# A change to a kernel

A Trainium2 kernel in raw Bass. Each change is traced through the code before it is run; then its result is given, and at the end why.

## The inputs

From the reference program:

~~~python
kernel_name = 'mk_decoder_preln_d1_seqx_r8_92eac3'
~~~

The reference program's inputs, by name, type and shape:

~~~text
x: float32 [16, 256, 128]
ctx_1024: float32 [16, 64, 128]
mask_BxSxS2_ik1: int32 [16, 256, 64]
L0_attn_W_q: float32 [128, 128]
L0_attn_W_k: float32 [128, 128]
L0_attn_W_v: float32 [128, 128]
L0_attn_W_out: float32 [128, 128]
L0_xattn_Wq: float32 [1024, 128]
L0_xattn_bq: float32 [1024]
L0_xattn_Wk: float32 [1024, 128]
L0_xattn_bk: float32 [1024]
L0_xattn_Wv: float32 [1024, 128]
L0_xattn_bv: float32 [1024]
L0_xattn_Wo: float32 [128, 1024]
L0_xattn_bo: float32 [128]
L0_ffn_w_router: float32 [8, 128]
L0_ffn_w1: float32 [8, 512, 128]
L0_ffn_b1: float32 [8, 512]
L0_ffn_w2: float32 [8, 128, 512]
L0_ffn_b2: float32 [8, 128]
~~~

## The kernel

This version passes the check below. Parts that the changes do not touch are left out, as marked.

~~~python
from contextlib import ExitStack
import concourse.bass as bass
import concourse.mybir as mybir
import numpy as np
F32, F32R, BF16 = mybir.dt.float32, mybir.dt.float32r, mybir.dt.bfloat16
I32, U32 = mybir.dt.int32, mybir.dt.uint32
ALU, ACT, AX = mybir.AluOpType, mybir.ActivationFunctionType, mybir.AxisListType
P = 128
NB, S, D = 16, 256, 128
ST = S // P
NH, DK = 16, 8
T2, DX = 64, 64
NX = 16
NPAIR = NX // 2
NE, FF = 8, 512
# ... lines 16 to 22 left out
MASKED = -1e20
SCALE_A, SCALE_B = DK ** -0.5, DX ** -0.5
# ... lines 25 to 27 left out
GROUPS = (10, 6)
FIRST = tuple(sum(GROUPS[:g]) for g in range(len(GROUPS)))
# ... lines 30 to 32 left out
NT = tuple((n * 2 * S - NE) // TN + NE for n in GROUPS)
TILE0 = tuple(sum(NT[:g]) for g in range(len(GROUPS) + 1))
TILES = [(g, i) for g in range(len(GROUPS)) for i in range(NT[g])]
TMAX = max(NT)
BESIDE = {11: 3, 12: 4, 13: 4, 14: 5, 15: 5}
NW = 4
WARM = {"turn_x2": {j: 8 for j in range(5, 11)}, "rank": {j: 8 for j in range(0, 5)}, "turn_p": {j: 8 for j in range(0, 11)}}
LATE = sum(BESIDE.values())
NL = 2 * NW
AHEAD = NL - 2
NX_IN = 5
COMBINED = {}
COMBINED_LATE = {30: 0, 31: 1, 32: 2, 33: 3, 34: 4, 35: 5, 36: 6, 38: 7, 40: 8, 42: 9}
SPLIT = {j: (j,) for j in range(NE)}
UNITS = {j: (2 * j + 6, 2 * j + 7) for j in range(-1, 5)}
EVENTS = (
    "const_p const_v const_k_ones const_ones const_ident_b query_side const_query fold_ps fold_hi fold_lo spread vec_ps vec_rows turn_vec_ps "
    "wqk_split ctx_split b2_parts vecs bv_cols ubias_ps ubias key_ps key_kept val_ps val_dve "
    "tri estride "
    "rstd_a xn turn_x xt xt_hi xt_lo qk_ps part0 rest part1 part2 "
    "v_ps v_cols max_ps max_a turn_max neg2 max_kept key_sc probs pv "
    "mask a_hi a_lo "
    "o_cols turn_o rec_a attn turn_attn attn_t proj x2 x2_bo rstd_2 rstd_3 xn2 turn_x2 x2t_hi x2t_lo "
    "xs_ps masked max_b sub_b exp_b sum_b p_b turn_p p_t p_t_act xo_ps x3 xn3 turn_x3 x3t "
    "route logits gate_2 chosen rank base slot "
    "neg_step rec_step w1_split zero_at table_step y_slot_step y_slot slot_step choose_step gate_step any_step moments_a moments_2 moments_3 "
    "w1_late turn_s xs_hi xs_lo up gelu down y combine_0 combine "
).split()
LOADS = (
    "wqk xk_xq xb ctx xv_xo wv_wo bo_wr_b2 w1 w1_out b2_out a_out_0 a_out_1 u_out_0 u_out_1 x parts_out stacks_0 stacks_1 max_rows a_in "
    "mask_in u_in scatter zero tile_0 tile_1 tile_2 tile_3 late_0 late_1 late_2 late_3 y_out_0 y_out_1 gather_0 gather_1 out "
).split()
class Waits:
    def __init__(self, eng, sem):
        self.eng, self.sem, self.passed = eng, sem, {}
    def wait_ge(self, event, count):
        if count > self.passed.get(event, 0):
            self.passed[event] = count
            self.eng.wait_ge(self.sem[event], count)
class Ring:
    def __init__(self, space, freed):
        self.space, self.freed, self.user, self.place = space, freed, {}, {}
        self.order = list(range(len(space)))
# ... lines 76 to 92 left out
    def at(self, kind, *at):
        return self.place[(kind, *at)]
def f32(ap):
    return ap.bitcast(F32)
def build(nc, x, ctx_t, mask, attn_w, xq, xk, xv, xo, xbias, bo, w_router, w1, w2, b2, out):
    with ExitStack() as stack:
        program(nc, stack, x, ctx_t, mask, attn_w, xq, xk, xv, xo, xbias, bo, w_router, w1, w2, b2, out)
def program(nc, stack, x, ctx_t, mask, attn_w, xq, xk, xv, xo, xbias, bo, w_router, w1, w2, b2, out):
    def sb(name, shape, dt=F32):
        return stack.enter_context(nc.sbuf_tensor(name, shape, dt))
# ... lines 103 to 106 left out
    a_all = dram("a_all", [NB, P, NX * T2], F32)
    u_all = dram("u_all", [NB, P, NPAIR * D], F32)
# ... lines 109 to 131 left out
    max_parts, max_rest = sb("max_parts", [P, ST, NPIECE, NH], BF16), sb("max_rest", [P, ST, NH])
    max_rows = sb("max_rows", [NPIECE * NH, S], BF16)
    probs = [sb(f"probs{n}", [P, 4, S]) for n in range(NPROB)]
    o_cols, rec_a, attn = sb("o_cols", [P, 4, S]), sb("rec_a", [P, ST, NH]), sb("attn", [P, ST, NH, DK])
    attn_t = sb("attn_t", [P, S])
    x2, xn2 = sb("x2", [P, ST, D]), sb("xn2", [P, ST, D])
    x2_bo = [sb(f"x2_bo_{n}", [P, ST, D]) for n in range(2)]
    x2t_hi, x2t_lo = sb("x2t_hi", [P, S], F32R), sb("x2t_lo", [P, S], F32R)
    stats_b, moments_b = sb("stats_b", [P, 2, ST, 6]), sb("moments_b", [P, 2, ST, 2])
    rstd_b = sb("rstd_b", [P, 2, ST])
    buffer0, buffer1 = sb("buffer0", [P, 4, 1024]), sb("buffer1", [P, 4, 1024])
    a_b, u_b = buffer0[:, 0, :], buffer0[:, 1, :].rearrange("p (q d) -> p q d", d=D)
    s_b = buffer1[:, 0:2, :].rearrange("p m (h t) -> p m h t", h=NX)
    p_t = buffer1[:, 2:4, :].rearrange("p a n -> p (a n)").rearrange("p (q s) -> p q s", q=NPAIR)
    a_hi, a_lo = sb("a_hi", [P, NX * T2], F32R), sb("a_lo", [P, NX * T2], F32R)
    mask_i, mask_neg, any_b = sb("mask_i", [P, ST, T2], I32), sb("mask_neg", [P, ST, T2]), sb("any_b", [P, ST])
    max_b, rec_b = sb("max_b", [P, ST, NX]), sb("rec_b", [P, ST, NX])
    xn3, x3t = [sb(f"xn3_{n}", [P, ST, D]) for n in range(2)], sb("x3t", [P, S])
    logits, top_v = sb("logits", [P, ST, NE]), sb("top_v", [P, ST, NE])
    top_i = sb("top_i", [P, ST, NE], U32)
    gate, gates = sb("gate", [P, 2, ST]), sb("gates", [P, NB, 2, ST])
    one_hot = sb("one_hot", [P, NB, ST, 2, NE], BF16)
    earlier, ones_b = sb("earlier", [P, P], BF16), sb("ones_b", [P, P], BF16)
    pos, base, sel = sb("pos", [P, ST, NE]), sb("base", [P, NE]), sb("sel", [P, ST, 2, NE])
    slot_f, slots = sb("slot_f", [P, NB, ST * 2]), sb("slots", [P, NB, ST * 2], U32)
    estride = sb("estride", [P, len(GROUPS), NE])
    tri, iota_t, iota_ti = sb("tri", [P, NE, NE]), sb("iota_t", [P, TMAX]), sb("iota_ti", [P, TMAX], I32)
    count, tiles_i = sb("count", [P, NE], I32), sb("tiles_i", [P, NE], I32)
    tiles, before_p, before = sb("tiles", [P, NE]), sb("before_p", [P, NE, NE]), sb("before", [P, NE])
    ge, skipped_p = sb("ge", [P, TMAX, NE]), sb("skipped_p", [P, TMAX, NE])
    expert_f, skipped, x_at_f = sb("expert_f", [P, TMAX]), sb("skipped", [P, TMAX]), sb("x_at_f", [P, TMAX])
    table = [sb(f"table_{g}", [1, 2, NT[g]], I32) for g in range(len(GROUPS))]
    zero_at = [sb(f"zero_at_{g}", [1, NE], I32) for g in range(len(GROUPS))]
    moved, y_slot_f = sb("moved", [P, NE]), sb("y_slot_f", [P, max(GROUPS) * ST * 2])
    moved_p, y_slots = sb("moved_p", [P, max(GROUPS) * ST * 2, NE]), sb("y_slots", [P, NB, ST * 2], U32)
    nothing = sb("nothing", [P, TN // P, D])
    b2p = [sb(f"b2p_{n}", [NPIECE, D], BF16) for n in range(NW)]
    setup_or_hidden, ctx_r = sb("setup_or_hidden", [P, 4 * 1024 + 16]), sb("ctx_r", [P, 2 * NB * T2], F32R)
    taken = 0
    def part_of(shared, size):
        nonlocal taken
        taken += size
# ... lines 174 to 184 left out
    ctx = part_of(setup_or_hidden, NB * T2)
    taken = 0
    ctx_hi, ctx_lo = part_of(ctx_r, NB * T2), part_of(ctx_r, NB * T2)
    x3_all = fold_w[:, :].rearrange("p (b m d) -> p b m d", b=NB, m=ST)
# ... lines 189 to 209 left out
    sem = {n: nc.alloc_semaphore(n) for n in EVENTS}
    sem.update({n: nc.alloc_semaphore(f"dma_{n}") for n in LOADS})
    def inside(b):
        return 0 <= b < NB
    def first_of(b):
        return b in FIRST
    def last_of(b):
        return b + 1 in FIRST or b + 1 == NB
# ... lines 218 to 229 left out
    def tile_at(j, k):
        before_it = sum(BESIDE.get(i, 0) for i in range(j))
        return before_it + k if k < BESIDE.get(j, 0) else None
    big = Ring([big0, big1, sums], {
# ... lines 234 to 239 left out
        "xs": lambda b, m: [("masked", 2 * b + m + 1)],
        "up": lambda t: [("gelu", t + 1)],
        "sums": lambda b: [("o_cols", b + 1)],
    })
    small = Ring([small0, small1], {
        "vec": lambda: [("vec_rows", 1)],
        "turn_vec": lambda: [("vecs", 1)],
        "turn_x": lambda b: [("xt_lo", b + 1)],
        "qk": lambda b: [("rest", b + 1)],
        "v": lambda b: [("v_cols", b + 1)],
        "turn_max": lambda b: [("max_kept", b + 1)],
        "turn_o": lambda b, m: [("attn", 2 * b + m + 1)],
        "turn_attn": lambda b: [("attn_t", b + 1)],
        "proj": lambda b: [("x2", b + 1)],
        "turn_x2": lambda b: [("x2t_lo", b + 1)],
        "turn_p": lambda b, k: [(("p_t_act", "p_t")[k % 2], 2 * b + k // 2 + 1)],
        "xo": lambda b: [("x3", b + 1)],
        "turn_x3": lambda b: [("x3t", b + 1)],
        "route": lambda b: [("logits", b + 1)],
        "rank": lambda b: [("base", b + 1)],
        "turn_s": lambda t: [("xs_lo", t + 1)],
        "down": lambda t: [("y", t + 1)],
    })
    def tensor_program(eng):
        pe = Waits(eng, sem)
        def three_passes(out, w_hi, w_lo, x_hi, x_lo, start=True):
            eng.matmul(out, w_hi, x_hi, start=start, stop=False)
            eng.matmul(out, w_hi, x_lo, start=False, stop=False)
            return eng.matmul(out, w_lo, x_hi, start=False, stop=True)
        def for_scores(b, m):
            return big.at("xs", b, m) if ("xs", b, m) in big.place else big.take(pe, "xs", b, m)
        def warm(b, step):
            if not inside(b) or b - 1 not in WARM[step]:
                return
            ps = for_scores(b, 0)
            for _ in range(WARM[step][b - 1]):
                eng.matmul(ps[:, 0:2 * P], wqk_hi[:, 0, :], wqk_hi[:, :, :].rearrange("p c n -> p (c n)"),
                           start=True, stop=True)
# ... lines 278 to 347 left out
        def values(b):
            if not inside(b):
                return
            pe.wait_ge("wv_wo", 16)
            pe.wait_ge("xt", b + 1)
            ps = small.take(pe, "v", b)
            for m in range(ST):
                last = eng.matmul(ps[:, m * P:(m + 1) * P], xt[b % 2][:, m * P:(m + 1) * P], wv_wo[:, 0, :],
                                  start=True, stop=True)
            last.then_inc(sem["v_ps"], 1)
# ... lines 358 to 500 left out
        def route(b):
# ... lines 502 to 505 left out
            ps = small.take(pe, "route", b)
# ... lines 507 to 509 left out
            last.then_inc(sem["route"], 1)
        def rank(b):
# ... lines 512 to 515 left out
            pe.wait_ge("chosen", b + 1)
            ps = small.take(pe, "rank", b)
            steps = [(0, earlier, 0), (1, ones_b, 0), (1, earlier, 1), (2, ones_b, 0), (2, ones_b, 1)]
            for n, (to, w, m) in enumerate(steps):
                for k in range(2):
                    last = eng.matmul(ps[:, to * NE:(to + 1) * NE], w[:, :], one_hot[:, b, m, k, :],
                                      start=(k == 0 and (n == 0 or steps[n - 1][0] != to)),
                                      stop=(k == 1 and (n + 1 == len(steps) or steps[n + 1][0] != to)))
            last.then_inc(sem["rank"], 1)
        def down(t):
            if t is None:
                return
            pe.wait_ge("gelu", t + 1)
            ps = small.take(pe, "down", t)
            for m in range(TN // P):
                eng.matmul(ps[:, m * D:(m + 1) * D], ones_b[0:NPIECE, :], b2_of(t), start=True, stop=False)
                for f in range(FB):
# ... lines 533 to 539 stand in the diff
            max_scores(a - 1 + 1, 5)
            times_v(a - 1, 7)
            max_scores(a - 1 + 1, 6)
            if j == -4:
                fold(0, fxk, fxq)
                fold(1, fxk, fxq)
            values(a - 1 + 1)
            turn_o(bb)
            turn_s(t[0])
            max_scores(a - 1 + 1, 7)
            if j == -2:
                for n in range(4):
                    key_side(n)
                    value_side(n)
            turn_x3(d - 1)
            turn_s(t[1])
            turn_attn(bb)
# ... lines 557 to 560 left out
            project(bb)
# ... lines 562 to 565 left out
            route(c)
# ... lines 567 to 576 left out
            warm(bb, "turn_x2")
            turn_x2(bb)
            down(t[1])
            warm(bb, "rank")
            rank(c)
            warm(bb, "turn_p")
# ... lines 583 to 585 left out
            cross_scores(bb, 0)
# ... lines 587 to 589 left out
            cross_scores(bb + 1 - 1, 1)
# ... lines 591 to 620 left out
        first = sum(BESIDE.values())
        turn_s(first)
        for t in range(first, len(TILES)):
            if t + 1 < len(TILES):
# ... lines 625 to 628 left out
        down(len(TILES) - 1)
    def scalar_program(eng):
# ... lines 631 to 747 left out
        def exp_b(b, m):
# ... lines 749 to 751 left out
            eng.activation(s_b[:, m, :, :], s_b[:, m, :, :], ACT.Exp, scale=SCALE_B).then_inc(sem["exp_b"], 1)
        def keep_x3t(b):
            if not inside(b):
                return
            ac.wait_ge("route", b)
# ... lines 757 to 772 left out
            for f in range(FB):
                last = eng.activation(hidden[t % 2][:, f, :], ps[:, f * TN:(f + 1) * TN], ACT.Gelu,
                                      bias=w2_of(t)[:, FB * D + f:FB * D + f + 1])
            last.then_inc(sem["gelu"], 1)
        def keep_y(t):
            if t is None:
                return
            g, i = TILES[t]
            ac.wait_ge(f"y_out_{t % 2}", 16 * (t // 2))
            ac.wait_ge("down", t + 1)
            eng.activation(y[t % 2][:, :, :].rearrange("p m d -> p (m d)"), small.at("down", t)[:, 0:TN // P * D],
                           ACT.Copy).then_inc(sem["y"], 1)
            ac.wait_ge("y", t + 1)
            eng.dma_start(y_dram[g][i * TN:(i + 1) * TN, :].rearrange("(n p) d -> p n d", p=P),
                          y[t % 2][:, :, :]).then_inc(sem[f"y_out_{t % 2}"], 16)
# ... lines 788 to 794 stand in the diff
            keep_x3t(d - 1 + 1 - 1)
            if j == -2:
                for n in range(4):
                    key_keep(n)
            keep_s(t[1])
            keep_attn_t(bb)
            keep_a(bb - 1 + 1)
            for n in UNITS.get(j, ())[0:1]:
                key_keep(n)
            keep_max(a)
            keep_s(t[2])
            gelu(t[0])
            keep_s(t[3])
            gelu(t[1])
            keep_xt(l)
            apply_x2(bb)
            keep_y(t[0])
            keep_x2t(bb)
# ... lines 813 to 838 left out
            keep_o(bb + 1)
# ... lines 840 to 842 left out
            for b in COMBINED.get(j - 1, ()) if j < NB else ():
                store_out(b)
        first = sum(BESIDE.values())
        stored = [b for j in COMBINED if j + 1 >= NB for b in COMBINED[j]]
        keep_s(first)
        for t in range(first, len(TILES)):
            if t + 1 < len(TILES):
# ... lines 850 to 855 left out
            if t - 2 in COMBINED_LATE:
                store_out(COMBINED_LATE[t - 2])
        keep_y(len(TILES) - 1)
        for t in range(len(TILES) - 2, len(TILES)):
            if t in COMBINED_LATE:
                store_out(COMBINED_LATE[t])
    def vector_program(eng):
        ve = Waits(eng, sem)
        def constants():
# ... lines 865 to 882 left out
            eng.tensor_tensor(tri[:, :, :], iota8[:, :].unsqueeze(2).to_broadcast([P, NE, NE]),
                              iota8[:, :].unsqueeze(1).to_broadcast([P, NE, NE]), ALU.is_ge).then_inc(sem["tri"], 1)
            for g in range(len(GROUPS)):
                eng.tensor_scalar(estride[:, g, :], iota8[:, :], float(STRIDE[g]), None, ALU.mult).then_inc(
# ... lines 887 to 908 left out
        def query_side():
            ve.wait_ge("xk_xq", 32)
            eng.tensor_tensor(fxq[:, :, 0:D - 1], fxq[:, :, 0:D - 1],
                              fxq[:, :, D - 1:D].to_broadcast([P, NPAIR, D - 1]), ALU.subtract).then_inc(
# ... lines 913 to 916 left out
        def spread_biases():
# ... lines 918 to 923 left out
            eng.tensor_copy(bv_cols[:, :, :], xb[:, 2, :].unsqueeze(2).to_broadcast([P, NPAIR, P])).then_inc(
# ... lines 925 to 981 left out
            ve.wait_ge("neg2", b)
            ve.wait_ge("max_ps", 8 * b + u + 1)
            eng.tensor_reduce(max_a[:, m, h0:h0 + 4].rearrange("p (a half) -> p half a", half=2), big.at("max", b, u)[:, :].rearrange(
                "p (half a t) -> p half a t", half=2, a=2), AX.X, ALU.max).then_inc(sem["max_a"], 1)
        def split_max(b):
            if not inside(b):
                return
            ve.wait_ge("turn_max", b)
            ve.wait_ge("max_a", 8 * (b + 1))
            eng.tensor_scalar(max_parts[:, :, 0, :], max_a[:, :, :], -1.0, None, ALU.mult).then_inc(sem["neg_step"], 1)
            ve.wait_ge("neg_step", 3 * b + 1)
            eng.scalar_tensor_tensor(max_rest[:, :, :], max_a[:, :, :], -1.0, max_parts[:, :, 0, :], ALU.mult,
                                     ALU.subtract).then_inc(sem["neg_step"], 1)
            ve.wait_ge("neg_step", 3 * b + 2)
            eng.tensor_copy(max_parts[:, :, 1, :], max_rest[:, :, :]).then_inc(sem["neg_step"], 1)
# ... lines 997 to 1010 stand in the diff
            if not inside(b):
                return
            for m in range(ST):
                ve.wait_ge("turn_o", 2 * b + m + 1)
                cols = small.at("turn_o", b, m)[:, :].rearrange("p (h w) -> p h w", w=32)
                eng.reciprocal(rec_a[:, m, :], cols[:, :, DK]).then_inc(sem["rec_a"], 1)
                ve.wait_ge("rec_a", 2 * b + m + 1)
                eng.tensor_tensor(attn[:, m, :, :], cols[:, :, 0:DK],
                                  rec_a[:, m, :].unsqueeze(2).to_broadcast([P, NH, DK]), ALU.mult).then_inc(
                    sem["attn"], 1)
        def norm_b(src, k, b):
            ve.wait_ge("x2" if k == 0 else "x3", b + 1)
            for m in range(ST):
                last = eng.bn_stats(stats_b[:, k, m, :], src[:, m, :])
            last.then_inc(sem[f"moments_{k + 2}"], 1)
# ... lines 1026 to 1045 left out
        def masked(b, m):
# ... lines 1047 to 1049 left out
            ve.wait_ge("mask", b + 1)
# ... lines 1051 to 1053 left out
            eng.tensor_tensor(s_b[:, m, :, :], big.at("xs", b, m)[:, :].rearrange("p (h t) -> p h t", h=NX),
                              mask_neg[:, m, :].unsqueeze(1).to_broadcast([P, NX, T2]), ALU.add).then_inc(
                sem["masked"], 1)
            ve.wait_ge("masked", 2 * b + m + 1)
# ... lines 1058 to 1064 left out
        def invert_sums(b):
# ... lines 1066 to 1068 left out
            ve.wait_ge("any_step", b + 1)
            eng.reciprocal(rec_b[:, :, :], rec_b[:, :, :]).then_inc(sem["rec_step"], 1)
            ve.wait_ge("rec_step", 2 * b + 1)
            eng.scalar_tensor_tensor(rec_b[:, :, :], any_b[:, :].unsqueeze(2).to_broadcast([P, ST, NX]), 0.0,
                                     rec_b[:, :, :], ALU.is_equal, ALU.mult).then_inc(sem["rec_step"], 1)
# ... lines 1074 to 1079 left out
            eng.tensor_copy(p_t[:, q0:q0 + 4, m * P:(m + 1) * P],
                            small.at("turn_p", b, k)[:, :].rearrange("p (q s) -> p q s", q=4)).then_inc(sem["p_t"], 1)
        def cross_residual(b):
            if not inside(b):
                return
            ve.wait_ge("x2_bo", b + 1)
            ve.wait_ge("xo_ps", b + 1)
            ve.wait_ge("ubias_ps", 2)
            eng.tensor_tensor(x3_all[:, b, :, :], small.at("xo", b)[:, 0:S].rearrange("p (m d) -> p m d", m=ST),
                              x2_bo[b % 2][:, :, :], ALU.add).then_inc(sem["x3"], 1)
            ve.wait_ge("rstd_3", 4 * b)
            norm_b(x3_all[:, b, :, :], 1, b)
        def choose(b):
            if not inside(b):
                return
            ve.wait_ge("gate_2", b)
            ve.wait_ge("chosen", b)
            ve.wait_ge("route", b + 1)
            eng.tensor_copy(logits[:, :, :].rearrange("p m e -> p (m e)"), small.at("route", b)[:, 0:ST * NE]).then_inc(
                sem["logits"], 1)
            ve.wait_ge("logits", b + 1)
            for m in range(ST):
                last = eng.max(top_v[:, m, :], logits[:, m, :])
            last.then_inc(sem["choose_step"], 1)
            ve.wait_ge("choose_step", 2 * b + 1)
            for m in range(ST):
                last = eng.max_index(top_i[:, m, :], top_v[:, m, :], logits[:, m, :])
            last.then_inc(sem["choose_step"], 1)
            ve.wait_ge("choose_step", 2 * b + 2)
            eng.tensor_tensor(one_hot[:, b, :, :, :], iota8[:, :].unsqueeze(1).unsqueeze(1).to_broadcast([P, ST, 2, NE]),
                              top_i[:, :, 0:2].unsqueeze(3).to_broadcast([P, ST, 2, NE]), ALU.is_equal).then_inc(
                sem["chosen"], 1)
        def give_slots(b):
            if not inside(b):
                return
            g = GROUP_OF[b]
            so_far = estride[:, g, :] if first_of(b) else base[:, :]
            if first_of(b) and g:
                ve.wait_ge("zero_at", g)
            ve.wait_ge("base", b)
            ve.wait_ge("rank", b + 1)
            ps = small.at("rank", b)
            eng.tensor_tensor(pos[:, :, :], ps[:, 0:ST * NE].rearrange("p (m e) -> p m e", m=ST),
                              so_far.unsqueeze(1).to_broadcast([P, ST, NE]), ALU.add).then_inc(sem["slot_step"], 1)
            ve.wait_ge("slot_step", 3 * b + 1)
            eng.tensor_tensor(base[:, :], ps[:, ST * NE:(ST + 1) * NE], so_far, ALU.add).then_inc(sem["base"], 1)
            eng.tensor_tensor(sel[:, :, :, :], one_hot[:, b, :, :, :],
                              pos[:, :, :].unsqueeze(2).to_broadcast([P, ST, 2, NE]), ALU.mult).then_inc(sem["slot_step"], 1)
            ve.wait_ge("slot_step", 3 * b + 2)
            eng.tensor_reduce(slot_f[:, b, :], sel[:, :, :, :].rearrange("p m k e -> p (m k) e"), AX.X,
                              ALU.add).then_inc(sem["slot_step"], 1)
            ve.wait_ge("slot_step", 3 * b + 3)
            eng.tensor_copy(slots[:, b, :], slot_f[:, b, :]).then_inc(sem["slot"], 1)
            if last_of(b):
                make_table(g)
        def make_table(g):
            n = NT[g]
            def by_tile(experts):
                return experts.unsqueeze(1).to_broadcast([P, n, NE])
            ve.wait_ge("base", FIRST[g] + GROUPS[g])
            eng.tensor_copy(zero_at[g][:, :], base[0:1, :]).then_inc(sem["zero_at"], 1)
            eng.scalar_tensor_tensor(count[:, :], base[:, :], float(TN - 1), estride[:, g, :], ALU.add,
                                     ALU.subtract).then_inc(sem["table_step"], 1)
            ve.wait_ge("table_step", 15 * g + 1)
            eng.tensor_scalar(tiles_i[:, :], count[:, :], TN.bit_length() - 1, None, ALU.logical_shift_right).then_inc(
                sem["table_step"], 1)
# ... lines 1146 to 1148 left out
            eng.tensor_tensor(before_p[:, :, :], tri[:, :, :], tiles[:, :].unsqueeze(1).to_broadcast([P, NE, NE]),
                              ALU.mult).then_inc(sem["table_step"], 1)
# ... lines 1151 to 1153 left out
            eng.tensor_tensor(ge[:, 0:n, :], iota_t[:, 0:n].unsqueeze(2).to_broadcast([P, n, NE]), by_tile(before[:, :]),
# ... lines 1155 to 1157 left out
            eng.tensor_tensor(skipped_p[:, 0:n, :], ge[:, 0:n, :], by_tile(tiles[:, :]), ALU.mult).then_inc(
# ... lines 1159 to 1165 left out
            eng.scalar_tensor_tensor(x_at_f[:, 0:n], expert_f[:, 0:n], float(STRIDE[g] // TN), skipped[:, 0:n], ALU.mult,
# ... lines 1167 to 1174 left out
            eng.scalar_tensor_tensor(moved[:, :], moved[:, :], float(TN), estride[:, g, :], ALU.mult,
                                     ALU.subtract).then_inc(sem["table_step"], 1)
            ve.wait_ge("table_step", 15 * g + 15)
            at = slice(FIRST[g], FIRST[g] + GROUPS[g])
            rows = GROUPS[g] * ST * 2
            eng.tensor_tensor(moved_p[:, 0:rows, :], one_hot[:, at, :, :, :].rearrange("p b m k e -> p (b m k) e"),
                              moved[:, :].unsqueeze(1).to_broadcast([P, rows, NE]), ALU.mult).then_inc(
# ... lines 1182 to 1187 left out
        def split_s(t):
            if t is None:
                return
            ve.wait_ge("up", t - 1)
            ve.wait_ge("xs_hi", t + 1)
            eng.tensor_tensor(xs_lo[t % 2], small.at("turn_s", t)[:, 0:TN], f32(xs_hi[t % 2]),
                              ALU.subtract).then_inc(sem["xs_lo"], 1)
        def split_late(t):
            ve.wait_ge(*loaded_in(t))
            ve.wait_ge("up", t + 1 - NW)
            eng.tensor_copy(w1_t[t % NW][:, 0:FF], w1_late[(t - LATE) % NL]).then_inc(sem["w1_late"], 1)
            ve.wait_ge("w1_late", 2 * (t - LATE) + 1)
            eng.tensor_tensor(w1_t[t % NW][:, FF:2 * FF], w1_late[(t - LATE) % NL], f32(w1_t[t % NW][:, 0:FF]),
                              ALU.subtract).then_inc(sem["w1_late"], 1)
        def combine(b):
            ve.wait_ge("gate_2", b + 1)
            ve.wait_ge(f"gather_{b % 2}", 64 * (b // 2 + 1))
            for k in range(2):
                if k:
                    ve.wait_ge("combine_0", b + 1)
                for m in range(ST):
                    last = eng.scalar_tensor_tensor(x3_all[:, b, m, :], yb[b % 2][:, 2 * m + k, :],
# ... lines 1210 to 1216 stand in the diff
            max_keep(a - 1 + 1, 5)
            max_keep(a - 1 + 1, 6)
            normalise(bb)
            split_s(t[0])
            max_keep(a - 1 + 1, 7)
            split_s(t[1])
            split_max(a - 1 + 1)
            if j == -2:
                for n in range(4):
                    value_keep(n)
            sum_p(d, 1)
            residual(bb)
            for n in UNITS.get(j, ())[0:1]:
                value_keep(n)
            invert_sums(d)
            split_s(t[2])
            choose(c)
            split_s(t[3])
            norm_a(l + 1 - 1 + 1)
            if j == -4:
                query_side()
                split_wqk()
                spread_biases()
                keep_fold(0)
                keep_fold(1)
            if j == -4:
                split_ctx()
                keep_vectors()
# ... lines 1245 to 1251 stand in the diff
                value_keep(n)
            keep_p(d, 1)
            max_keep(a + 1, 0)
            keep_p(d, 3)
            masked(d + 1, 0)
            split_s(t[4])
            for b in COMBINED.get(j, ()):
                combine(b)
            split_s(t[5])
            masked(d + 1, 1)
            max_keep(a + 1, 1)
            rest_qk(l)
            max_keep(a + 1, 2)
            max_keep(a + 1, 3)
            cross_residual(d + 1 - 1)
            if j == -4:
                keep_fold(2)
# ... lines 1269 to 1282 stand in the diff
            eng.memset(ident[:, :], 0.0).then_inc(sem["const_p"], 1)
            po.wait_ge("const_p", 1)
            eng.affine_select(out=ident[:, :], in_=ident[:, :], compare_op=ALU.not_equal, fill=1.0, base=0,
                              pattern=[[-1, P]], channel_multiplier=1).then_inc(sem["const_p"], 1)
            po.wait_ge("const_p", 2)
            eng.tensor_copy(ident_b[:, :], ident[:, :]).then_inc(sem["const_ident_b"], 1)
            eng.iota(iota_i[:, :], pattern=[[1, NE]], base=0, channel_multiplier=0).then_inc(sem["const_p"], 1)
            eng.memset(spread[:, :], 0.0).then_inc(sem["const_p"], 1)
            eng.iota(iota_ti[:, :], pattern=[[1, TMAX]], base=0, channel_multiplier=0).then_inc(sem["const_p"], 1)
            po.wait_ge("const_ones", 1)
            eng.affine_select(out=earlier[:, :], in_=ones_b[:, :], compare_op=ALU.is_gt, fill=0.0, base=0,
                              pattern=[[1, P]], channel_multiplier=-1).then_inc(sem["const_p"], 1)
        def root_a(b):
            if not inside(b):
                return
            po.wait_ge("const_v", 6)
            po.wait_ge("moments_a", 2 * b + 2)
            po.wait_ge("xn", b)
            eng.tensor_tensor(rstd_a[:, :], moments_a[:, :, 1], eps_col[:, :], ALU.add).then_inc(sem["rstd_a"], 1)
            eng.tensor_tensor(shift_a[:, :], moments_a[:, :, 0], minus_one[:, :], ALU.mult).then_inc(sem["rstd_a"], 1)
            po.wait_ge("rstd_a", 4 * b + 1)
            eng.tensor_tensor(rstd_a[:, :], rstd_a[:, :], minus_half[:, :], ALU.pow).then_inc(sem["rstd_a"], 1)
            po.wait_ge("rstd_a", 4 * b + 3)
            eng.tensor_tensor(shift_a[:, :], shift_a[:, :], rstd_a[:, :], ALU.mult).then_inc(sem["rstd_a"], 1)
        def split_rest(b):
# ... lines 1308 to 1310 left out
            po.wait_ge("parts_out", 96 * b)
            po.wait_ge("rest", b + 1)
            eng.tensor_copy(part[1], rest[:, :]).then_inc(sem["part1"], 1)
            po.wait_ge("part1", b + 1)
            eng.tensor_tensor(part[2], rest[:, :], part[1], ALU.subtract).then_inc(sem["part2"], 1)
        def root_b(b, k):
            if not inside(b):
                return
            po.wait_ge(f"moments_{k + 2}", 2 * b + 2)
            po.wait_ge(f"xn{k + 2}", b)
            eng.tensor_tensor(rstd_b[:, k, :], moments_b[:, k, :, 1], eps_col[:, :], ALU.add).then_inc(
                sem[f"rstd_{k + 2}"], 1)
            eng.tensor_tensor(shift_b[:, k, :], moments_b[:, k, :, 0], minus_one[:, :], ALU.mult).then_inc(
                sem[f"rstd_{k + 2}"], 1)
            po.wait_ge(f"rstd_{k + 2}", 4 * b + 1)
            eng.tensor_tensor(rstd_b[:, k, :], rstd_b[:, k, :], minus_half[:, :], ALU.pow).then_inc(
                sem[f"rstd_{k + 2}"], 1)
            po.wait_ge(f"rstd_{k + 2}", 4 * b + 3)
            eng.tensor_tensor(shift_b[:, k, :], shift_b[:, k, :], rstd_b[:, k, :], ALU.mult).then_inc(
                sem[f"rstd_{k + 2}"], 1)
        def rest_a(b):
            if not inside(b):
                return
            po.wait_ge("xs_ps", 2 * b)
            po.wait_ge("a_hi", b + 1)
            eng.tensor_tensor(a_lo[:, :], a_b, f32(a_hi[:, :]), ALU.subtract).then_inc(sem["a_lo"], 1)
        def add_bo(b):
            if not inside(b):
                return
            po.wait_ge("bo_wr_b2", 48)
            po.wait_ge("x3", b - 1)
# ... lines 1342 to 1347 stand in the diff
            po.wait_ge("max_b", 2 * b + m + 1)
            eng.tensor_tensor(s_b[:, m, :, :], s_b[:, m, :, :],
                              max_b[:, m, :].unsqueeze(2).to_broadcast([P, NX, T2]), ALU.subtract).then_inc(
                sem["sub_b"], 1)
        def weigh_p(b, m):
            if not inside(b):
                return
            po.wait_ge("rec_step", 2 * b + 2)
            eng.tensor_tensor(s_b[:, m, :, :], s_b[:, m, :, :],
                              rec_b[:, m, :].unsqueeze(2).to_broadcast([P, NX, T2]), ALU.mult).then_inc(sem["p_b"], 1)
        def weigh_experts(b):
            if not inside(b):
                return
            po.wait_ge("choose_step", 2 * b + 1)
            eng.tensor_tensor(gate[:, 0, :], top_v[:, :, 1], top_v[:, :, 0], ALU.subtract).then_inc(sem["gate_step"], 1)
            po.wait_ge("gate_step", 4 * b + 1)
            eng.tensor_tensor(gate[:, 1, :], euler[:, :], gate[:, 0, :], ALU.pow).then_inc(sem["gate_step"], 1)
            po.wait_ge("gate_step", 4 * b + 2)
            eng.tensor_tensor(gate[:, 0, :], gate[:, 1, :], one[:, :], ALU.add).then_inc(sem["gate_step"], 1)
            po.wait_ge("gate_step", 4 * b + 3)
            eng.tensor_tensor(gates[:, b, 0, :], gate[:, 0, :], minus_one[:, :], ALU.pow).then_inc(sem["gate_step"], 1)
            po.wait_ge("gate_step", 4 * b + 4)
            eng.tensor_tensor(gates[:, b, 1, :], gate[:, 1, :], gates[:, b, 0, :], ALU.mult).then_inc(sem["gate_2"], 1)
        def scatter(b):
            if not inside(b):
                return
            po.wait_ge("slot", b + 1)
            po.wait_ge("scatter", 64 * b)
# ... lines 1376 to 1381 left out
        def gather(b):
            po.wait_ge("y_slot", GROUP_OF[b] + 1)
            for k in range(2):
                po.wait_ge(f"y_out_{k}", 16 * ((TILE0[GROUP_OF[b] + 1] + 1 - k) // 2))
            po.wait_ge("combine", b - 1)
            for at in range(2 * ST):
                eng.indirect_dma_start(yb[b % 2][:, at, :], None, y_dram[GROUP_OF[b]],
                                       bass.IndirectOffsetOnAxis(ap=y_slots[:, b, at:at + 1], axis=0),
                                       bounds_check=NT[GROUP_OF[b]] * TN - 1, oob_is_err=True).then_inc(
                    sem[f"gather_{b % 2}"], 16)
        def split_w1(e):
            po.wait_ge("w1", 16 * (e + 1))
            po.wait_ge("w1_out", 16 * e)
            eng.tensor_copy(w1_split[:, 0:FF], w1_raw[:, :]).then_inc(sem["w1_split"], 1)
            po.wait_ge("w1_split", 2 * e + 1)
# ... lines 1397 to 1409 stand in the diff
            root_a(l + 1 - 1 + 1)
            for b in COMBINED.get(j, ()):
                gather(b)
            scatter(c + 1 - 1)
            sub_max(d + 1, 0)
            weigh_experts(c + 1 - 1)
            split_rest(l + 1 - 1)
            sub_max(d + 1, 1)
            root_b(d + 1 - 1, 1)
        for t in range(sum(BESIDE.values()), len(TILES)):
            if t in COMBINED_LATE:
                gather(COMBINED_LATE[t])
        for b in range(FIRST[-1], NB):
            gather(b)
    def sync_program(eng):
# ... lines 1425 to 1433 left out
        def store_parts(b):
# ... lines 1435 to 1440 left out
            for n in range(NPIECE, 0, -1):
                eng.dma_start(parts_dram[b % 2][0, to:to + n].rearrange("k p s -> p k s"), parts[:, 0:n, 0, :]).then_inc(
                    sem["parts_out"], 16)
                eng.dma_start(parts_dram[b % 2][1, to:to + n].rearrange("k p s -> p k s"),
                              parts[:, NPIECE - n, 1, :].unsqueeze(1).to_broadcast([P, n, S])).then_inc(
# ... lines 1446 to 1459 left out
        def load_keys(b):
# ... lines 1461 to 1466 left out
            sp.wait_ge("mask", b)
            eng.dma_start(mask_i[:, :, :], mask[b].rearrange("(n p) t -> p n t", p=P)).then_inc(sem["mask_in"], 16)
# ... lines 1469 to 1498 left out
        def load_tile(t):
            g, i = TILES[t]
# ... lines 1501 to 1505 left out
            sp.wait_ge("scatter", 64 * (FIRST[g] + GROUPS[g]))
# ... lines 1507 to 1509 left out
            if t >= LATE:
                sp.wait_ge("pv", 8 * NB)
                sp.wait_ge("turn_o", 2 * NB)
# ... lines 1513 to 1526 left out
        def load_tiles(end):
            nonlocal loaded
            while loaded < min(end, len(TILES)) and TILES[loaded][0] <= begun:
                load_tile(loaded)
                loaded += 1
        def tile_step(t, ahead=NW):
            nonlocal done
            if t is None:
                return
            done = t + 1
            load_tiles(done + ahead)
        def store_out(b):
            sp.wait_ge("combine", b + 1)
            eng.dma_start(out[b].rearrange("(n p) d -> p n d", p=P), x3_all[:, b, :, :]).then_inc(sem["out"], 16)
        def begin_group(g):
            nonlocal begun
# ... lines 1543 to 1549 stand in the diff
            for e in SPLIT.get(j, ()):
                load_w1(e)
            load_x(l + 1)
            if j == -4:
                load("wqk", wqk_raw[:, :, :], attn_w[:, 0:2, :])
                load("xk_xq", fxk, xk)
                load("xk_xq", fxq, xq)
                load("xb", xb[:, :, :], xbias)
                load("ctx", ctx[:, :], ctx_t)
                load("xv_xo", fxv, xv)
                load("xv_xo", fxo, xo)
                load("wv_wo", wv_wo[:, :, :], attn_w[:, 2:4, :])
                load("bo_wr_b2", bo_all[:, :], bo.partition_broadcast(P))
                load("bo_wr_b2", wr[:, :], w_router)
                load("bo_wr_b2", b2_sb[:, :], b2)
            load_stacks(l - 1 + 1 - 1)
# ... lines 1566 to 1576 left out
            load_keys(bb + 1)
# ... lines 1578 to 1590 left out
        for t in range(sum(BESIDE.values()), len(TILES)):
            tile_step(t, AHEAD)
        for b in range(FIRST[-1], NB):
            store_out(b)
        sp.wait_ge("out", 16 * NB)
# ... lines 1596 to 1601 left out
def kernel(x, ctx_1024, mask_BxSxS2_ik1, L0_attn_W_q, L0_attn_W_k, L0_attn_W_v, L0_attn_W_out, L0_xattn_Wq,
# ... lines 1603 to 1609 left out
    arrays = {
        "x": A(x),
        "ctx_t": A(ctx_1024).reshape(NB * T2, D).T,
        "mask": A(mask_BxSxS2_ik1),
# ... lines 1614 to 1630 left out
    out = nc.dram_tensor("out", (NB, S, D), F32, kind="ExternalOutput").ap()
    build(nc, *aps.values(), out)
    r = run_bass_kernel_spmd(nc, [arrays], core_ids=[0])
    return r.results[0]["out"]
~~~

## The check

Each version is built for the chip and then run in the instruction-level simulator with its race detector on. The run must end, and the outputs must be finite and agree with the reference within bounds. A version can fail by a data race, a semaphore race, a deadlock, NaN or inf, wrong values, a read of memory that it has not written, or a refusal by the build. The simulator fills memory that was never written with NaN and refuses most reads of bytes that still belong to an earlier tile.

## Change 1, to the kernel above

~~~diff
--- before.py
+++ after.py
@@ -533,7 +533,7 @@
                     last = eng.matmul(ps[:, m * D:(m + 1) * D], hidden[t % 2][:, f, m * P:(m + 1) * P],
                                       w2_of(t)[:, f * D:(f + 1) * D], start=False, stop=(f == FB - 1))
             last.then_inc(sem["down"], 1)
-        for j in range(-5, NB + 4):
+        for j in range(-6, NB + 5):
             l, a, bb, d, c = j + 4, j + 2, j + 1, j, j - 1
             t = [tile_at(j, k) for k in range(6)]
             times_v(a - 1, 6)
@@ -788,7 +788,7 @@
         def store_out(b):
             ac.wait_ge("combine", b + 1)
             eng.dma_start(out[b].rearrange("(n p) d -> p n d", p=P), x3_all[:, b, :, :]).then_inc(sem["out"], 16)
-        for j in range(-5, NB + 5):
+        for j in range(-6, NB + 5):
             l, a, bb, d, c = j + 4, j + 2, j + 1, j, j - 1
             t = [tile_at(j, k) for k in range(6)]
             keep_s(t[0])
@@ -997,14 +997,10 @@
             ve.wait_ge("neg_step", 3 * b + 3)
             eng.tensor_tensor(max_parts[:, :, 2, :], max_rest[:, :, :], max_parts[:, :, 1, :], ALU.subtract).then_inc(
                 sem["neg2"], 1)
-        def mask_keep(b):
-            if not inside(b):
-                return
-            ve.wait_ge("masked", 2 * b)
-            ve.wait_ge("rec_step", 2 * b)
-            ve.wait_ge("mask_in", 16 * (b + 1))
-            eng.tensor_scalar(mask_neg[:, :, :], mask_i[:, :, :], 0.0, MASKED / SCALE_B, ALU.is_equal,
-                              ALU.mult).then_inc(sem["mask"], 1)
+        def any_keep(b):
+            if not inside(b):
+                return
+            ve.wait_ge("rec_step", b)
             ve.wait_ge("mask", b + 1)
             eng.tensor_reduce(any_b[:, :], mask_neg[:, :, :], AX.X, ALU.max).then_inc(sem["any_step"], 1)
         def normalise(b):
@@ -1210,7 +1206,7 @@
                                                     gates[:, b, k, m:m + 1], x3_all[:, b, m, :], ALU.mult, ALU.add)
                 last.then_inc(sem["combine" if k else "combine_0"], 1)
         constants()
-        for j in range(-5, NB + 3):
+        for j in range(-6, NB + 5):
             l, a, bb, d, c = j + 4, j + 2, j + 1, j, j - 1
             t = [tile_at(j, k) for k in range(6)]
             max_keep(a - 1 + 1, 4)
@@ -1245,7 +1241,7 @@
             split_xt(l)
             if j == 0:
                 split_b2()
-            mask_keep(bb)
+            any_keep(bb)
             split_x2(bb)
             give_slots(c)
             for n in UNITS.get(j, ())[1:2]:
@@ -1269,14 +1265,13 @@
                 keep_fold(3)
                 keep_value_bias()
             sum_p(d + 1, 0)
-            if j == NB:
-                for t_ in range(sum(BESIDE.values()), len(TILES)):
-                    split_s(t_)
-                    split_late(t_)
-                    if t_ in COMBINED_LATE:
-                        combine(COMBINED_LATE[t_])
-                for b in range(FIRST[-1], NB):
-                    combine(b)
+        for t in range(sum(BESIDE.values()), len(TILES)):
+            split_s(t)
+            split_late(t)
+            if t in COMBINED_LATE:
+                combine(COMBINED_LATE[t])
+        for b in range(FIRST[-1], NB):
+            combine(b)
     def gpsimd_program(eng):
         po = Waits(eng, sem)
         def constants():
@@ -1342,6 +1337,14 @@
             po.wait_ge("x2", b + 1)
             eng.tensor_tensor(x2_bo[b % 2][:, :, :], x2[:, :, :], bo_all[:, :].unsqueeze(1).to_broadcast([P, ST, D]),
                               ALU.add).then_inc(sem["x2_bo"], 1)
+        def mask_keep(b):
+            if not inside(b):
+                return
+            po.wait_ge("masked", 2 * b)
+            po.wait_ge("any_step", b)
+            po.wait_ge("mask_in", 16 * (b + 1))
+            eng.tensor_scalar(mask_neg[:, :, :], mask_i[:, :, :], 0.0, MASKED / SCALE_B, ALU.is_equal,
+                              ALU.mult).then_inc(sem["mask"], 1)
         def sub_max(b, m):
             if not inside(b):
                 return
@@ -1397,13 +1400,13 @@
             eng.tensor_tensor(w1_split[:, FF:2 * FF], w1_raw[:, :], f32(w1_split[:, 0:FF]),
                               ALU.subtract).then_inc(sem["w1_split"], 1)
         constants()
-        for j in range(-5, NB + 4):
+        for j in range(-6, NB + 5):
             l, a, bb, d, c = j + 4, j + 2, j + 1, j, j - 1
             t = [tile_at(j, k) for k in range(6)]
             for e in SPLIT.get(j, ()):
                 split_w1(e)
+            mask_keep(bb)
             rest_a(bb)
-            root_b(bb, 0)
             weigh_p(d, 0)
             add_bo(bb + 1 - 1)
             weigh_p(d + 1 - 1, 1)
@@ -1543,7 +1546,7 @@
             zero_behind(g)
             begun = g
             load_tiles(done + NW)
-        for j in range(-5, NB + 3):
+        for j in range(-6, NB + 5):
             l, a, bb, d, c = j + 4, j + 2, j + 1, j, j - 1
             t = [tile_at(j, k) for k in range(6)]
             store_parts(l - 1 + 1 - 1)
~~~

### Trace

1. The hunks, in order:
 - PE loop: `range(-5, NB + 4)` becomes `range(-6, NB + 5)`.
 - Scalar loop: the start moves from -5 to -6.
 - Vector: `mask_keep` (writes `mask_neg`, increments `mask`) is replaced by `any_keep`, which reduces `mask_neg` into `any_b` and waits on `rec_step` b and `mask` b+1.
 - Vector loop: range becomes -6 to NB+4.
 - Vector call site: `mask_keep(bb)` becomes `any_keep(bb)`.
 - Vector tail: the late-tile block leaves `if j == NB` and follows the loop.
 - GpSimd: `mask_keep` is added, waiting on `masked` 2b, `any_step` b and `mask_in` 16(b+1).
 - GpSimd loop: range -6 to NB+4; `mask_keep(bb)` is added before `rest_a(bb)`; the line `root_b(bb, 0)` is removed.
 - Sync loop: range -6 to NB+4.

2. Loop ends. At j=-6, l=-2, a=-4, bb=-5, d=-6, c=-7. Is any real batch or tile reached? `tile_at(-6, k)` tests `k < BESIDE.get(-6, 0)`, that is k < 0, so it gives None. `UNITS` has keys -1 to 4, `SPLIT` 0 to 7, and `COMBINED` is empty. The printed bodies begin `if not inside(b): return`, or return on a None tile. `load_x(l + 1)` gets -1, and its body is left out. At j=20, bb=21, d=20, c=19, all outside 0..15. The last real c=15 falls at j=16, inside both the old and new ranges. The printed calls therefore do nothing in the added trips.

3. Vector tail. Formerly it ran in trip j=16 after `sum_p(d + 1, 0)`. Trips 17 and 18 followed, with c=16 and 17. `choose(15)` and `give_slots(15)` run at c=15, in trip 16 before the old block. Moving the block after the loop leaves it behind the same real work. `split_s(t)` and `split_late(t)` keep their order and bodies. It closes on c=15 being reached at j=16.

4. `mask_neg` on GpSimd. Are the operands legal? `mask_i` and `mask_neg` are both `sb(...)`, so SBUF; the Trainium skill's GPSIMD page forbids only PSUM. The two scalars are immediates. Who fills `mask_i`? `load_keys` does so by DMA with `sem["mask_in"], 16`. Before reloading, the loader waits on `mask` b, which the GpSimd instruction increments on completion.

5. Does overwriting `mask_neg` wait for its readers? For b=1, GpSimd waits on `masked` 2 and `any_step` 1: both halves of `masked(0, m)` and the reduction of batch 0 are complete. For b=7 the counts are 14 and 7; for b=15 they are 30 and 15. The new reader waits on `mask` b+1. `masked(b, m)` waits on `mask` b+1 too. Read-after-write and write-after-read both close.

6. Can the moved mask form a cycle? `mask_keep(1)` sits in GpSimd trip j=0. It needs `masked(0, 1)` and `any_keep(0)`, both in Vector trip j=-1, where d+1=0 and bb=0. `any_keep(0)` needs `mask_keep(0)` in GpSimd trip -1, whose waits are 0, 0 and the DMA count 16. For b=15 the same one-trip distance holds. No cycle comes from the mask itself.

7. `any_b` overwrite. The old Vector `mask_keep(b)` waited on `rec_step` 2b, so both operations of `invert_sums(b - 1)` had finished. The new wait is `rec_step` b. `invert_sums` increments `rec_step` twice a batch, and its second operation reads `any_b`. For b=1 the new wait asks for 1, while the read completes at 2. Is the read ordered with the new write some other way? In trip j=0, `invert_sums(0)` precedes `any_keep(1)` on the Vector queue. The pieces between them include `choose(c)`, which for c inside waits on `choose_step` from a later Vector instruction. At j=0, c=-1, so that is skipped; `split_xt(l)` and others are left out. The skill's PSUM page calls the Vector queue strict FIFO, and its VectorE page describes a drain before the next operation starts, with the warning that this does not make a read-after-write safe. Here it is a write after a read, and nothing shown says how the race detector treats that. It stays a weakened wait, possible but not certain as a fault.

8. `root_b(bb, 0)`. Is it called anywhere else? After the change the GpSimd loop reads: `split_w1`, `mask_keep(bb)`, `rest_a(bb)`, `weigh_p(d, 0)`, `add_bo`, `weigh_p(d + 1 - 1, 1)`, `root_a`, `gather`, `scatter`, `sub_max`, `weigh_experts`, `split_rest`, `sub_max`, then `root_b(d + 1 - 1, 1)`. The hunk and the printed lines cover the whole loop without a gap. Only k=1 remains, so the k=0 call is lost, not moved.

9. What the lost call did. With k=0 it waited on `moments_2` and `xn2`, wrote `rstd_b[:, 0, :]` and `shift_b[:, 0, :]`, and incremented `rstd_2` four times per batch through `sem[f"rstd_{k + 2}"]`. With k=1 the same name expands to `rstd_3`. No other printed line increments `rstd_2`, so on what is printed it stays at 0 for the whole run.

10. Who needs it? `norm_b(src, k, b)` with k=0 waits on `x2` and increments `moments_2`; it produces the statistics of the second norm. `apply_x2(bb)` on the scalar engine, first real at j=-1 with bb=0, is the named consumer that feeds `xn2`. Its body is left out. Its inputs from another engine can be covered by a wait on a semaphore that the writer raises, and the final writes of `root_b(0, 0)` raise only `rstd_2`: counts 3 and 4 are the `pow` and the last multiply. A consumer ordered after them therefore waits for `rstd_2` 4.

11. Following that wait. Scalar stops in `apply_x2(0)` in trip -1, ahead of `keep_y`, `keep_x2t(0)` and every later trip. `xn2` does not appear, so `turn_x2(0)` on PE gets no input; route, scores and the later Vector steps starve. `sp.wait_ge("out", 16 * NB)` asks for 256 and cannot be met. The parallel `ve.wait_ge("rstd_3", 4 * b)` before `norm_b(..., 1, b)` suggests a matching Vector wait on `rstd_2` in `residual`, also left out, which would block from b=1.

12. Could the kernel run on instead? Only if `apply_x2` had no wait on `rstd_2`. It would then read `rstd_b[:, 0, :]`, which no remaining printed line writes, and meet NaN or an unwritten read. That also fails, but the semaphore protocol printed for k=1 (its users wait on `rstd_3` counts) makes a stuck wait the expected form.

13. Weighing. The range changes, the tail move and the mask's semaphores close. The `rec_step` b wait is weaker than 2b, a possible race, and its first use (`any_keep(1)`, trip 0) comes after the scalar engine's stop in trip -1. The lost `root_b(bb, 0)` holds on every schedule: `rstd_2` is never raised, the scalar engine waits at batch 0, and the run cannot end. The forecast is a deadlock, resting on the left-out `apply_x2` waiting for that event.

Verdict before the run: it deadlocks (chance of passing: 2 in 100).

### Result

The version deadlocked.

~~~text
DeadlockException: Deadlock detected!
simulate(): machine quiescent with 10 timeline(s) still parked — deadlock:
  Core 0: ACT is stuck at I-5697 (Activation, kernel.py:656): rstd_2 (Sem160) is 0 and must be >= 4. Nothing found on this core adds to it.
  Core 0: SP is stuck at I-11141 (DMACopy, kernel.py:1482): key_kept (Sem122) is 5 and must be >= 6. ACT I-5706 (Activation, kernel.py:639) would add 1, but comes 7 instructions after I-5697, where ACT is stuck; 10 more instructions would add to it.
  Core 0: PE is stuck at I-475 (EventSemaphore, just before kernel.py:438): xn2 (Sem162) is 0 and must be >= 1. ACT I-5698 (Activation, kernel.py:656) would add 1, but comes 1 instruction after I-5697, where ACT is stuck; 15 more instructions would add to it.
  Core 0: PL is stuck at I-9876 (TensorTensor, kernel.py:1352): max_b (Sem168) is 0 and must be >= 1. DVE I-7660 (TensorReduce, kernel.py:1054) would add 1, but comes 6 instructions after I-7650, where DVE is stuck; 31 more instructions would add to it.
  Core 0: DVE is stuck at I-7650 (TensorTensor, kernel.py:1041): x2t_hi (Sem164) is 0 and must be >= 1. ACT I-5700 (Activation, kernel.py:738) would add 1, but comes 2 instructions after
~~~

## Trying a fix

Steps 8 to 11 found it: ACT waits at I-5697 for `rstd_2` 4, value 0, with no adder, because `root_b(bb, 0)` was deleted. Its restoration supplies all four increments. Step 7's weakened wait is mended too: `any_keep` waits on `rec_step` 2b. The printed message is cut in the DVE line.

~~~diff
--- before.py
+++ after.py
@@ -1001,5 +1001,5 @@
             if not inside(b):
                 return
-            ve.wait_ge("rec_step", b)
+            ve.wait_ge("rec_step", 2 * b)
             ve.wait_ge("mask", b + 1)
             eng.tensor_reduce(any_b[:, :], mask_neg[:, :, :], AX.X, ALU.max).then_inc(sem["any_step"], 1)
@@ -1408,4 +1408,5 @@
             mask_keep(bb)
             rest_a(bb)
+            root_b(bb, 0)
             weigh_p(d, 0)
             add_bo(bb + 1 - 1)
~~~

`root_b(bb, 0)` again gives four `rstd_2` increments a batch, after the mask, whose waits reach only the previous trip. `rec_step` 2b is met by `invert_sums(b - 1)`, earlier in the same Vector trip, and covers its last read of `any_b`. The mask stays on GpSimd and the new ranges stay. The remaining risk is a fault in left-out lines that the deadlock hid, such as another moved order around the late tiles; the printed waits close. Chance of passing: 88 in 100.

The patched version passed the check.

The run confirms that restoring `root_b(bb, 0)` cures the deadlock and that the moved mask, the new ranges and the moved tail hold with it. No part of the change's aim is given up. The `rec_step` hunk was not tested alone, so the run does not show whether it was needed; the patched version was not run on a chip.

## Why change 1 failed

The deciding rule, from the message and the code, is that each wait needs an increment able to meet it. Before the change, `root_b(bb, 0)` after `rest_a(bb)` supplied both the arithmetic on `rstd_b[:, 0, :]` and `shift_b[:, 0, :]` and the increments that ACT counts.

A chip would hang too: the Trainium skill's page on debugging hangs lists an unsatisfiable set of semaphore waits as a usual cause (not run).

The trace in hindsight. Step 8 decided it by reading the GpSimd loop body whole; steps 9 and 10 gave the count that the message prints. Steps 10 to 12 rested on `apply_x2`, whose body is left out; the message does not name it, but shows the ACT instruction just before the one that raises `xn2` waiting for `rstd_2`. The guessed `rstd_2` wait in `residual` stays unseen: DVE stopped earlier. Step 10 goes too far where it says that a consumer ordered after the writes therefore waits for `rstd_2` 4: it can also be ordered through another engine that made that wait. Step 12 says that the users for k=1 wait on `rstd_3`, but the one such wait printed outside `root_b` stands before `norm_b`, which overwrites the moments that `root_b` reads; outside `root_b`, no wait of a reader of `rstd_b[:, 1, :]` is printed.

Step 7 calls `ve.wait_ge("rec_step", b)` a weakened wait. From b=1 on it adds no wait at all: `invert_sums(b - 1)` has already passed `rec_step` 2b - 1, and `Waits` skips a count that is not higher. The failing run did not test it, since DVE stopped before `any_keep(1)`; the patched version asks for `2 * b`.

To carry over. When an edit removes a call from an engine's loop, list the semaphores that it raised and the bytes that it wrote, expanding names built from an argument. Then check that a remaining or added call, on any engine, still supplies them, or that nothing waits for or reads them any more. Here `root_b` with 1 remained while the only raiser of `rstd_2` was gone.
